# Spacing of the indirect row scatters and gathers on the GpSimd queue in the mixture-of-experts stages, with its scratch column buffer

A Trainium2 kernel in raw Bass, reviewed for correctness before it was run.

## The reference

~~~python
import numpy as np
import jax
import jax.numpy as jnp
def _softmax(x, axis=-1):
    return jax.nn.softmax(x, axis=axis)
def _gelu(x):
    return jax.nn.gelu(x, approximate=True)
def _silu(x):
    return jax.nn.silu(x)
def _sigmoid(x):
    return jax.nn.sigmoid(x)
def _layernorm(x, axis=-1, eps=1e-05):
    m = jnp.mean(x, axis=axis, keepdims=True)
    v = jnp.var(x, axis=axis, keepdims=True)
    return (x - m) / jnp.sqrt(v + eps)
def _scatter_add(tgt, idx, src, axis=0):
    return tgt.at[idx].add(src)
def _segment_sum(src, seg, n):
    return jax.ops.segment_sum(src, seg, n)
kernel_name = 'mk_macaron_d1_jaxref_r4_f7536b'
def setup_inputs(seed: int=0):
    np.random.seed(seed)
    _w = jnp.asarray
    def _L0_attn_setup():
        import jax, jax.numpy as jnp
        import numpy as np
        D_MODEL = 256
        D_STATE = 64
        D_HEAD = 64
        N_HEADS = 16
        D_INNER = D_HEAD * N_HEADS
        K = 4
        BATCH = 4
        SEQ = 1024
        LN_EPS = 1e-05
        def _ssd_scan(xh, Bm, Cm, A_param):
            A_disc = jnp.exp(-jnp.exp(A_param))
            def step(h, inp):
                x_t, B_t, C_t = inp
                h = h * A_disc + B_t[:, None, None, :] * x_t[..., None]
                y_t = jnp.einsum('bhdn,bn->bhd', h, C_t)
                return (h, y_t)
            b = xh.shape[0]
            h0 = jnp.zeros((b, N_HEADS, D_HEAD, D_STATE), xh.dtype)
            xs = (jnp.swapaxes(xh, 0, 1), jnp.swapaxes(Bm, 0, 1), jnp.swapaxes(Cm, 0, 1))
            _, ys = jax.lax.scan(step, h0, xs)
            return jnp.swapaxes(ys, 0, 1)
        key = jax.random.key(seed)
        k0, k1, k2, k3, k4 = jax.random.split(key, 5)
        x = jax.random.normal(k0, (BATCH, SEQ, D_MODEL), jnp.float32)
        in_proj_w = jax.random.normal(k1, (2 * D_INNER + 2 * D_STATE, D_MODEL), jnp.float32) / np.sqrt(D_MODEL).astype(np.float32)
        conv_w = jax.random.normal(k2, (D_INNER, 1, K), jnp.float32) * 0.5
        conv_b = jax.random.normal(k3, (D_INNER,), jnp.float32) * 0.1
        A_param = jnp.broadcast_to(-jnp.log(jnp.arange(1, D_STATE + 1, dtype=jnp.float32))[None, None, :], (N_HEADS, D_HEAD, D_STATE))
        ln_w = jnp.ones((D_INNER,), jnp.float32)
        ln_b = jnp.zeros((D_INNER,), jnp.float32)
        out_proj_w = jax.random.normal(k4, (D_MODEL, D_INNER), jnp.float32) / np.sqrt(D_INNER).astype(np.float32)
        return {'x': x, 'in_proj_w': in_proj_w, 'conv_w': conv_w, 'conv_b': conv_b, 'A_param': A_param, 'ln_w': ln_w, 'ln_b': ln_b, 'out_proj_w': out_proj_w}
    _L0_attn_in = _L0_attn_setup()
    def _L0_ffn_setup():
        import jax, jax.numpy as jnp
        import numpy as np
        B, S, H = (1, 512, 256)
        E, K = (16, 4)
        G, TG = (4, 2)
        I_MOE = 128
        N_SH = 2
        SCALE = 2.5
        def _mlp(x, gw, uw, dw):
            return jax.nn.silu(x @ gw.T) * (x @ uw.T) @ dw.T
        def _route(x2d, router_weight, e_bias):
            T = x2d.shape[0]
            scores = jax.nn.sigmoid(x2d @ router_weight.T)
            sc = scores + e_bias[None, :]
            group_scores = jnp.sum(jax.lax.top_k(sc.reshape(T, G, E // G), 2)[0], axis=-1)
            _, gidx = jax.lax.top_k(group_scores, TG)
            gmask = jnp.zeros((T, G), sc.dtype).at[jnp.arange(T)[:, None], gidx].set(1.0)
            smask = jnp.repeat(gmask, E // G, axis=1)
            masked = jnp.where(smask > 0, sc, 0.0)
            _, tidx = jax.lax.top_k(masked, K)
            tw = jnp.take_along_axis(scores, tidx, axis=1)
            tw = tw / (jnp.sum(tw, axis=-1, keepdims=True) + 1e-20)
            tw = tw * SCALE
            return (tidx, tw)
        def _moe_forward(hidden_states, router_weight, e_bias, gate_w, up_w, down_w, sh_gate_w, sh_up_w, sh_down_w):
            orig_shape = hidden_states.shape
            x = hidden_states.reshape(-1, H)
            T = x.shape[0]
            tidx, tw = _route(x, router_weight, e_bias)
            g = jnp.einsum('th,eih->tei', x, gate_w)
            u = jnp.einsum('th,eih->tei', x, up_w)
            h = jax.nn.silu(g) * u
            yo = jnp.einsum('tei,ehi->teh', h, down_w)
            combine = jnp.zeros((T, E), tw.dtype).at[jnp.arange(T)[:, None], tidx].add(tw)
            routed = jnp.einsum('te,teh->th', combine, yo)
            shared = _mlp(hidden_states.reshape(-1, H), sh_gate_w, sh_up_w, sh_down_w)
            return (routed + shared).reshape(orig_shape)
        key = jax.random.key(seed)
        ks = jax.random.split(key, 9)
        s = 0.02
        return {'hidden_states': jax.random.normal(ks[0], (B, S, H), jnp.float32), 'router_weight': jax.random.normal(ks[1], (E, H), jnp.float32) * s, 'e_bias': jnp.zeros((E,), jnp.float32), 'gate_w': jax.random.normal(ks[2], (E, I_MOE, H), jnp.float32) * s, 'up_w': jax.random.normal(ks[3], (E, I_MOE, H), jnp.float32) * s, 'down_w': jax.random.normal(ks[4], (E, H, I_MOE), jnp.float32) * s, 'sh_gate_w': jax.random.normal(ks[5], (N_SH * I_MOE, H), jnp.float32) * s, 'sh_up_w': jax.random.normal(ks[6], (N_SH * I_MOE, H), jnp.float32) * s, 'sh_down_w': jax.random.normal(ks[7], (H, N_SH * I_MOE), jnp.float32) * s}
    _L0_ffn_in = _L0_ffn_setup()
    _d = {'L0_attn_x': _L0_attn_in['x'], 'L0_attn_in_proj_w': _L0_attn_in['in_proj_w'], 'L0_attn_conv_w': _L0_attn_in['conv_w'], 'L0_attn_conv_b': _L0_attn_in['conv_b'], 'L0_attn_A_param': _L0_attn_in['A_param'], 'L0_attn_ln_w': _L0_attn_in['ln_w'], 'L0_attn_ln_b': _L0_attn_in['ln_b'], 'L0_attn_out_proj_w': _L0_attn_in['out_proj_w'], 'L0_ffn_router_weight': _L0_ffn_in['router_weight'], 'L0_ffn_e_bias': _L0_ffn_in['e_bias'], 'L0_ffn_gate_w': _L0_ffn_in['gate_w'], 'L0_ffn_up_w': _L0_ffn_in['up_w'], 'L0_ffn_down_w': _L0_ffn_in['down_w'], 'L0_ffn_sh_gate_w': _L0_ffn_in['sh_gate_w'], 'L0_ffn_sh_up_w': _L0_ffn_in['sh_up_w'], 'L0_ffn_sh_down_w': _L0_ffn_in['sh_down_w']}
    _x0 = _d['L0_attn_x']
    _d['L0_attn_x'] = jax.random.normal(jax.random.fold_in(jax.random.key(seed), 1), (4, 1024, 256), dtype=_x0.dtype)
    del _x0
    return _d
def reference(L0_attn_x, L0_attn_in_proj_w, L0_attn_conv_w, L0_attn_conv_b, L0_attn_A_param, L0_attn_ln_w, L0_attn_ln_b, L0_attn_out_proj_w, L0_ffn_router_weight, L0_ffn_e_bias, L0_ffn_gate_w, L0_ffn_up_w, L0_ffn_down_w, L0_ffn_sh_gate_w, L0_ffn_sh_up_w, L0_ffn_sh_down_w):
    def _L0_attn_ref(x, in_proj_w, conv_w, conv_b, A_param, ln_w, ln_b, out_proj_w):
        import jax, jax.numpy as jnp
        import numpy as np
        D_MODEL = 256
        D_STATE = 64
        D_HEAD = 64
        N_HEADS = 16
        D_INNER = D_HEAD * N_HEADS
        K = 4
        BATCH = 4
        SEQ = 1024
        LN_EPS = 1e-05
        def _ssd_scan(xh, Bm, Cm, A_param):
            A_disc = jnp.exp(-jnp.exp(A_param))
            def step(h, inp):
                x_t, B_t, C_t = inp
                h = h * A_disc + B_t[:, None, None, :] * x_t[..., None]
                y_t = jnp.einsum('bhdn,bn->bhd', h, C_t)
                return (h, y_t)
            b = xh.shape[0]
            h0 = jnp.zeros((b, N_HEADS, D_HEAD, D_STATE), xh.dtype)
            xs = (jnp.swapaxes(xh, 0, 1), jnp.swapaxes(Bm, 0, 1), jnp.swapaxes(Cm, 0, 1))
            _, ys = jax.lax.scan(step, h0, xs)
            return jnp.swapaxes(ys, 0, 1)
        b, L, _ = x.shape
        xBC = x @ in_proj_w.T
        xc = xBC[..., :D_INNER]
        z = xBC[..., D_INNER:2 * D_INNER]
        Bm = xBC[..., 2 * D_INNER:2 * D_INNER + D_STATE]
        Cm = xBC[..., 2 * D_INNER + D_STATE:]
        xt = jnp.swapaxes(xc, 1, 2)
        y = jax.lax.conv_general_dilated(xt, conv_w, window_strides=(1,), padding=[(K - 1, 0)], feature_group_count=D_INNER, dimension_numbers=('NCH', 'OIH', 'NCH'))
        xc = jnp.swapaxes(y + conv_b[None, :, None], 1, 2)
        xc = jax.nn.silu(xc)
        xh = xc.reshape(b, L, N_HEADS, D_HEAD)
        yssd = _ssd_scan(xh, Bm, Cm, A_param).reshape(b, L, D_INNER)
        yg = yssd * jax.nn.silu(z)
        mu = yg.mean(-1, keepdims=True)
        var = yg.var(-1, keepdims=True)
        yn = (yg - mu) / jnp.sqrt(var + LN_EPS) * ln_w + ln_b
        return yn @ out_proj_w.T
    def _L0_ffn_ref(hidden_states, router_weight, e_bias, gate_w, up_w, down_w, sh_gate_w, sh_up_w, sh_down_w):
        import jax, jax.numpy as jnp
        import numpy as np
        B, S, H = (1, 512, 256)
        E, K = (16, 4)
        G, TG = (4, 2)
        I_MOE = 128
        N_SH = 2
        SCALE = 2.5
        def _mlp(x, gw, uw, dw):
            return jax.nn.silu(x @ gw.T) * (x @ uw.T) @ dw.T
        def _route(x2d, router_weight, e_bias):
            T = x2d.shape[0]
            scores = jax.nn.sigmoid(x2d @ router_weight.T)
            sc = scores + e_bias[None, :]
            group_scores = jnp.sum(jax.lax.top_k(sc.reshape(T, G, E // G), 2)[0], axis=-1)
            _, gidx = jax.lax.top_k(group_scores, TG)
            gmask = jnp.zeros((T, G), sc.dtype).at[jnp.arange(T)[:, None], gidx].set(1.0)
            smask = jnp.repeat(gmask, E // G, axis=1)
            masked = jnp.where(smask > 0, sc, 0.0)
            _, tidx = jax.lax.top_k(masked, K)
            tw = jnp.take_along_axis(scores, tidx, axis=1)
            tw = tw / (jnp.sum(tw, axis=-1, keepdims=True) + 1e-20)
            tw = tw * SCALE
            return (tidx, tw)
        def _moe_forward(hidden_states, router_weight, e_bias, gate_w, up_w, down_w, sh_gate_w, sh_up_w, sh_down_w):
            orig_shape = hidden_states.shape
            x = hidden_states.reshape(-1, H)
            T = x.shape[0]
            tidx, tw = _route(x, router_weight, e_bias)
            g = jnp.einsum('th,eih->tei', x, gate_w)
            u = jnp.einsum('th,eih->tei', x, up_w)
            h = jax.nn.silu(g) * u
            yo = jnp.einsum('tei,ehi->teh', h, down_w)
            combine = jnp.zeros((T, E), tw.dtype).at[jnp.arange(T)[:, None], tidx].add(tw)
            routed = jnp.einsum('te,teh->th', combine, yo)
            shared = _mlp(hidden_states.reshape(-1, H), sh_gate_w, sh_up_w, sh_down_w)
            return (routed + shared).reshape(orig_shape)
        return _moe_forward(hidden_states, router_weight, e_bias, gate_w, up_w, down_w, sh_gate_w, sh_up_w, sh_down_w)
    x = L0_attn_x
    x = x + 0.5 * _L0_ffn_ref(_layernorm(x, axis=-1), L0_ffn_router_weight, L0_ffn_e_bias, L0_ffn_gate_w, L0_ffn_up_w, L0_ffn_down_w, L0_ffn_sh_gate_w, L0_ffn_sh_up_w, L0_ffn_sh_down_w)
    x = x + _L0_attn_ref(_layernorm(x, axis=-1), L0_attn_in_proj_w, L0_attn_conv_w, L0_attn_conv_b, L0_attn_A_param, L0_attn_ln_w, L0_attn_ln_b, L0_attn_out_proj_w)
    x = x + 0.5 * _L0_ffn_ref(_layernorm(x, axis=-1), L0_ffn_router_weight, L0_ffn_e_bias, L0_ffn_gate_w, L0_ffn_up_w, L0_ffn_down_w, L0_ffn_sh_gate_w, L0_ffn_sh_up_w, L0_ffn_sh_down_w)
    return x
_drawn_inputs = setup_inputs
def setup_inputs(seed=0):
    import zlib
    import numpy as np
    out = dict(_drawn_inputs(seed))
    spreads = {'L0_attn_ln_w': (1.0, 0.2), 'L0_attn_ln_b': (0.0, 0.1), 'L0_ffn_e_bias': (0.0, 0.52)}
    factors = {'L0_ffn_router_weight': 8.0,
     'L0_ffn_gate_w': 4.041,
     'L0_ffn_up_w': 4.003,
     'L0_ffn_down_w': 4.011,
     'L0_ffn_sh_gate_w': 3.55,
     'L0_ffn_sh_up_w': 3.536,
     'L0_ffn_sh_down_w': 3.525}
    for name, (base, spread) in spreads.items():
        noise = np.random.default_rng([zlib.crc32(name.encode()), seed]).standard_normal(out[name].shape)
        drawn = base * np.exp(spread * noise) if base else spread * noise
        out[name] = jnp.asarray(drawn.astype(out[name].dtype))
    for name, factor in factors.items():
        out[name] = (out[name] * factor).astype(out[name].dtype)
    return out
~~~

## The kernel before

This version passed the check below.

Parts that the change does not touch are left out, as marked.

~~~python
from contextlib import ExitStack
from dataclasses import dataclass, field
import math
import concourse.bass as bass
from concourse import mybir
P = 128
D = 256
KT = D // P
TOK = 4096
TILE = 512
SUB = TILE // P
NT = TOK // TILE
E = 16
SH = 2
NU = SH + E
GROUPS = 4
EPG = E // GROUPS
NB = TOK // P
GT = (3, 3, 2)
NG = len(GT)
TILE0 = [sum(GT[0:g]) for g in range(NG)]
GB = [SUB * n for n in GT]
GMAX = max(GB)
NP = NB // 2
PAIR0 = [2 * t for t in TILE0]
PAD = E * (P - 1)
BLOCKS = [sum(GB[0:g + 1]) for g in range(NG)]
TILES = -(-((4 * TOK + PAD + (E - 4) * (P - 1)) // P) // 4) * 4
READY = [(4 * P * n - PAD) // P // 4 * 4 for n in BLOCKS[0:-1]] + [TILES]
USED = [-(-((4 * P * n + PAD) // P) // 4) * 4 for n in BLOCKS[0:-1]] + [TILES]
TILE_AT = [0] + READY[0:-1]
RP = [(b - a) // 2 for a, b in zip(TILE_AT, READY)]
XQ = 4
YO = 4
GBUF = 4
REST_SCATTER = (0, 0, 0)
REST_GATHER = (0, 0, 0)
PIECES_W = [(0, SH), (SH, SH + 6), (SH + 6, SH + 11), (SH + 11, NU)]
FIRST_NORMALIZE = {("route", 5): 3, ("both", 6): 4, ("both", 8): 5, ("shared", 2): 6, ("shared", 3): 7}
SECOND_NORMALIZE = {("route", 1): 2, ("shared", 2): 3, ("both", 6): 4, ("both", 8): 5, ("route", 10): 6, ("shared", 4): 7}
HEAD = 7
START = HEAD - 1
AHEAD = 2
TURN_H = 2
DOWN_ROUTED = 4
DOWN_SHARED = 3
COMBINE = 4
DIRECT = 3
PER = 6
WORDS = [(2 * n + PER - 1) // PER for n in RP]
LOGITS = ((0, 0), (1, 0), (0, 2 * P))
ROUND = 12582912.0
SENTINEL = -3.0e38
TAKEN = -2.0e38
LN_EPS = 1e-5
DI = 1024
CT = DI // P
NST = 64
HALF = P // 2
TAPS = 4
BATCH = 4
PAIRS = DI // 2
COL_Z, COL_BC, COL_CB = DI, 2 * DI, 2 * DI + P
NCOL = 2 * DI + 2 * P
MAX_RATE = 1.25
F32 = mybir.dt.float32
F32R = mybir.dt.float32r
U32 = mybir.dt.uint32
I32 = mybir.dt.int32
ALU = mybir.AluOpType
ACT = mybir.ActivationFunctionType
AX = mybir.AxisListType
def pairs_of_tiles(eng, body):
    for par in range(2):
        body(par, par)
    with eng.Fori(1, NT // 2 - 1) as i:
        for par in range(2):
            body(i * 2 + par, par)
    for par in range(2):
        body(NT - 2 + par, par)
def more(t, ahead):
    return not isinstance(t, int) or t + ahead < NT
def ffn_events(fresh):
    for r in range(0, 6):
        yield "route", r
    for r in range(0, 2 if fresh else 4):
        yield "shared", r
    for r in range(6, 10):
        yield "both", r
    for r in range(10, 12):
        yield "route", r
    if fresh:
        for r in range(2, 4):
            yield "shared", r
    else:
        yield "shared", 4
    for r in range(12, 16):
        yield "route", r
    if fresh:
        yield "shared", 4
    yield "shared", 5
    if fresh:
        for r in (10, 11):
            yield "shared", r
    for g in range(NG):
        for i in range(RP[g]):
            yield "routed", (g, i)
        if g == 0 and not fresh:
            for r in (10, 11):
                yield "shared", r
    for r in (12, 13, 14, 15):
        yield "shared", r
UNITS_OF = {"route": 0, "both": SH, "shared": SH, "routed": 1}
@dataclass
class Slot:
    event: int
    first: bool
    last: bool
    unit: int | None = None
    turns: list = field(default_factory=list)
    turn_h: int | None = None
    down: int | None = None
class Slots:
    def __init__(self, events):
        self.events = events
        self.slots, self.first, self.of_unit, self.units, self.of_output = [], {}, [], [], []
        outputs = [(kind, n) for kind, n in events if kind != "route"]
        for k in range(START, len(events)):
            kind, n = events[k]
            self.first[k] = len(self.slots)
            for u in range(max(1, UNITS_OF[kind])):
                slot = Slot(k, u == 0, u + 1 >= UNITS_OF[kind])
                if UNITS_OF[kind]:
                    slot.unit = len(self.units)
                    self.units.append((kind, n, u))
                    self.of_unit.append(len(self.slots))
                self.slots.append(slot)
        self.count = len(self.slots)
        for k in range(START + 1, len(events)):
            self.slots[self.turned_in(k)].turns.append(k)
        done = [s for s in self.slots if s.unit is not None and s.last]
        for yy, slot in enumerate(done):
            routed = self.units[slot.unit][0] == "routed"
            if routed:
                self.slots[self.of_unit[slot.unit] + TURN_H].turn_h = slot.unit
            at = self.of_unit[slot.unit] + (DOWN_ROUTED if routed else DOWN_SHARED)
            if at >= self.count:
                at = len(self.slots)
                self.slots.append(Slot(len(events), False, False))
            self.slots[at].down = yy
            self.of_output.append(slot.unit)
    def turned_in(self, k):
        return max(self.first[k] - AHEAD, 0)
    def routed_before(self, j):
        return sum(kind == "routed" for kind, _, _ in self.units[0:j])
    def of_pair(self, n):
        return [self.of_unit[j] for j, (kind, _, _) in enumerate(self.units) if kind == "routed"][n]
    def combine(self, g, b):
        return self.of_pair(USED[g] // 2 - 1) + DOWN_ROUTED + COMBINE + 8 * b // 5
    def stored_ahead_of(self, g, b):
        late = [n for n in range(sum(RP)) if self.of_pair(n) + DOWN_ROUTED >= self.combine(g, b) + 1]
        return late[0] if late else sum(RP)
class Places:
    def __init__(self, nc, label, base):
        self.nc, self.label, self.end, self.of = nc, label, base, {}
    def put(self, name, shape, dt=F32, at=None):
        start = self.end if at is None else at
        size = (math.prod(shape[1:]) * 4 + 31) // 32 * 32
        if at is None:
            self.end += size
        self.of[name] = start
        return self.nc.alloc_sbuf_tensor_at(f"{self.label}_{name}", shape, dt, offset=start)
def ffn_stage(nc, whole, consts, label, base, banks, src, dst, scratch, w, shared_sems, nth, spots=None):
    ident, upper, ones_m = consts["ident"], consts["upper"], consts["ones"]
    places = Places(nc, label, base)
    def sb(name, shape, dt=F32):
        return places.put(name, shape, dt, spots and spots[name])
    def sem(name):
        if name not in shared_sems:
            shared_sems[name] = whole.enter_context(nc.semaphore(f"ffn_{name}"))
        return shared_sems[name]
    def sems(name, n):
        return [sem(f"{name}{i}") for i in range(n)]
    xT_ps, gu_ps, hT_ps, y_ps = banks
    fresh = nth == 0
    xT_bank = [xT_ps[:, 0], xT_ps[:, 1]] if fresh else [hT_ps[:, 0], xT_ps[:, 1]]
    hT_bank = [hT_ps[:, 0], hT_ps[:, 1]] if fresh else [hT_ps[:, 1], xT_ps[:, 0]]
    LAST = tuple(("shared", r) for r in (12, 13, 14, 15))
    EVENTS = list(ffn_events(fresh))
    OUTPUTS = [(kind, n) for kind, n in EVENTS if kind != "route"]
    def turned(k):
        return xT_bank[k % 2 if fresh or k >= HEAD else 0]
    wgu = sb("wgu", [P, E, KT, 2 * P])
    wd = sb("wd", [P, E, D])
    xq = sb("xq", [P, XQ, SUB, D])
    yo = sb("yo", [P, YO, TILE])
    xn = sb("xn", [P, NB, D])
    xin = sb("xin", [P, NT, SUB, D])
    gbuf = sb("gbuf", [P, GBUF, 4, D])
    xT = sb("xT", [P, 2, TILE])
    sg = sb("sg", [P, 2, 2 * P])
    h = sb("h", [P, 2, 2 * P])
    hT = sb("hT", [P, 4, 2 * P])
    wgu_sh = sb("wgu_sh", [P, SH, KT, 2 * P])
    wd_sh = sb("wd_sh", [P, SH, D])
    blank = gbuf[:, 0]
    score_of = [sb("score0", [P, GMAX * E]), sb("score1", [P, GMAX * E])]
    sc_of = sb("sc", [P, GMAX * E])
    pmax_of = sb("pmax", [P, GMAX * GROUPS * 2])
    pmin_of = sb("pmin", [P, GMAX * GROUPS * 2])
    top1_of = sb("top1", [P, GMAX * GROUPS])
    mid1_of = sb("mid1", [P, GMAX * GROUPS])
    mid2_of = sb("mid2", [P, GMAX * GROUPS])
    gsum_of = sb("gsum", [P, GMAX * GROUPS])
    grank_of = sb("grank", [P, GMAX * GROUPS])
    beats_of = sb("beats", [P, GMAX * GROUPS])
    gmask_of = sb("gmask", [P, GMAX * GROUPS], U32)
    seek_of = sb("seek", [P, GMAX * (E + 4)])
    found_of = sb("found", [P, GMAX * (E + 4)])
    top8_of = sb("top8", [P, GMAX * 8])
    mask_of = sb("mask", [P, GMAX * E])
    wt_of = sb("wt", [P, GMAX * E])
    tsum_of = sb("tsum", [P, GMAX])
    counts_of = sb("counts", [P, 2 * GMAX * E])
    tot_of = sb("tot", [P, GMAX * E])
    run_of = sb("run", [P, GMAX * E])
    s8_of = sb("s8", [P, GMAX * 8])
    si_of = sb("si", [P, 3 * GMAX * 4], I32)
    wr = sb("wr", [P, KT, E])
    bias = sb("bias", [P, E])
    later = sb("later", [P, GROUPS])
    half_neg = sb("half_neg", [P, SUB])
    idle = sb("idle", [P, 2 * NB])
    bn = sb("bn", [P, SUB, 6])
    mv = sb("mv", [P, NT, SUB, 2])
    var = sb("var", [P, NT, SUB])
    rstd = sb("rstd", [P, NT, SUB])
    nbias = sb("nbias", [P, NT, SUB])
    bounds = sb("bounds", [P, NG * 2 * E])
    sign = sb("sign", [P, NG * 2 * E])
    sizes = sb("sizes", [P, 2 * E])
    starts = sb("starts", [P, 2 * E])
    open_at, open_end, space, rest_of, limit, jump, leap = (sb(n, [P, E]) for n in
                                                            "open_at open_end space rest_of limit jump leap".split())
    seg_long, seg_short = sb("seg_long", [P, E, GB[0]]), sb("seg_short", [P, E, GB[2]])
    seg = [seg_long, seg_long, seg_short]
    rows = [sb(f"rows{g}", [P, GB[g], 4], U32) for g in range(NG)]
    w4 = [sb(f"w4_{g}", [P, GB[g], 4]) for g in range(NG)]
    e_of = sb("e_of", [P, 1])
    words = [sb(f"words{g}", [1, WORDS[g]], I32) for g in range(NG)]
    small_in = sem("small_in")
    w_in = sems("w_in", len(PIECES_W))
    init_done = sem("init_done")
    filled = sems("filled", NG)
    x_in = sems("x_in", NT)
    q_in = sems("q_in", XQ)
    var_ready = sem("var_ready")
    rstd_ready = sem("rstd_ready")
    nbias_ready = sem("nbias_ready")
    xn_ready = sem("xn_ready")
    xT_in_psum = sem("xT_in_psum")
    xT_ready = sem("xT_ready")
    logits_in_psum = sem("logits_in_psum")
    score_ready = sem("score_ready")
    mask_ready = sem("mask_ready")
    counts_in_psum = sem("counts_in_psum")
    counts_copied = sem("counts_copied")
    rows_ready = sem("rows_ready")
    weights_ready = sem("weights_ready")
    e_ready = sem("e_ready")
    words_in_psum = sem("words_in_psum")
    words_ready = sem("words_ready")
    scattered = sems("scattered", NG)
    slot_done = sem("slot_done")
    silu_done = sem("silu_done")
    gated = sem("gated")
    hT_copied = sem("hT_copied")
    part_out = sem("part_out")
    y_out = sem("y_out")
    yo_stored = sems("yo_stored", YO)
    gathered = sems("gathered", GBUF)
    combined = sem("combined")
    stored = sems("stored", NT)
    chain = sem("chain")
    xg, yg = scratch["xg"], scratch["yg"]
    src_v = src.rearrange("(t p s) d -> t p s d", p=P, s=SUB)
    dst_v = dst.rearrange("(t p s) d -> t p s d", p=P, s=SUB)
    xg_v, yg_v = (a.rearrange("(q p s) d -> q p s d", p=P, s=SUB) for a in (xg, yg))
    at_event = {e: k for k, e in enumerate(EVENTS)}
    FILL = [0] + [n // 4 for n in USED]
    FINAL = [("shared", 14), ("shared", 15)]
    ROUTES = [(k, n) for k, (kind, n) in enumerate(EVENTS) if kind in ("route", "both")]
    COUNT_AT = [("shared", 0) if fresh else ("route", 5), ("route", 15), ("routed", (0, 5))]
    PACK_AT = [("both", 6) if fresh else ("shared", 3), ("shared", 5) if fresh else ("routed", (0, 1)), ("routed", (0, 11))]
    shifted = DIRECT if fresh else 0
    def group_of_pair(r):
        return max(g for g in range(NG) if PAIR0[g] <= r)
    def routed_before(g):
        return sum(RP[0:g])
    def routed_pair(n):
        g = max(g for g in range(NG) if routed_before(g) <= n)
        return g, n - routed_before(g)
    def outputs_before(kinds, yy):
        return sum(kind in kinds for kind, _ in OUTPUTS[0:yy])
    SLOTS = Slots(EVENTS)
    UNITS = SLOTS.units
    def after_event(k):
        return START if k < START else k + 1
    def sync(sp, other):
        def load_weights(piece):
            a, b = PIECES_W[piece]
            to_gu, to_d = (wgu_sh, wd_sh) if piece == 0 else (wgu[:, a - SH:b - SH], wd[:, a - SH:b - SH])
            sp.dma_start(to_gu.rearrange("p n k c -> p n (k c)"), w["gate_up"][:, a:b, :]).then_inc(w_in[piece], 16)
            sp.dma_start(to_d[:], w["down"][:, a:b, :]).then_inc(w_in[piece], 16)
        def fill(g):
            for q in range(FILL[g], FILL[g + 1]):
                sp.dma_start(xg_v[q], blank).then_inc(filled[g], 16)
        def load_quad(load):
            for g in range(NG):
                if 2 * load == routed_before(g):
                    sp.wait_ge(scattered[g], 16 * 4 * GB[g] * (nth + 1))
            if load >= XQ:
                sp.wait_ge(slot_done, SLOTS.turned_in(at_event["routed", routed_pair(2 * (load - XQ) + 1)]) + 1)
            sp.dma_start(xq[:, load % XQ], xg_v[load]).then_inc(q_in[load % XQ], 16)
        def store_y(n):
            sp.wait_ge(y_out, n + 1)
            sp.dma_start(yg_v[n // 2][:, 2 * (n % 2):2 * (n % 2) + 2, :],
                         yo[:, n % YO, :].rearrange("p (s d) -> p s d", s=2)).then_inc(yo_stored[n % YO], 16)
        def store_tile(t):
            sp.wait_ge(combined, SUB * (t + 1))
            sp.dma_start(dst_v[t], xin[:, t]).then_inc(stored[t], 16)
        sp.dma_start(wr[:], w["router"]).then_inc(small_in, 16)
        sp.dma_start(bias[:], w["e_bias"].partition_broadcast(P)).then_inc(small_in, 16)
        def load_tiles(ts):
            for t in ts:
                sp.dma_start(xin[:, t], src_v[t]).then_inc(x_in[t], 16)
        if fresh:
            load_tiles(range(NT))
            load_weights(0)
        else:
            load_tiles(range(4))
            load_weights(0)
            yield
            load_tiles(range(4, NT - 1))
            yield
            load_tiles((NT - 1,))
        next(other, None)
        if fresh:
            sp.wait_ge(init_done, 5)
            fill(0)
        for piece in range(1, len(PIECES_W)):
            load_weights(piece)
        if fresh:
            fill(1)
            fill(2)
        pairs = sum(RP)
        early = (DOWN_ROUTED + AHEAD) // 2
        for q in range(XQ + early):
            load_quad(q)
        ahead = [SLOTS.stored_ahead_of(group_of_pair(2 * t), SUB * (t + 1) - 1 - 2 * PAIR0[group_of_pair(2 * t)])
                 for t in range(TILE0[NG - 1])]
        for n in range(pairs):
            store_y(n)
            if n % 2 == 0 and XQ + early + n // 2 < pairs // 2:
                load_quad(XQ + early + n // 2)
            for t in range(TILE0[NG - 1]):
                if ahead[t] == n:
                    store_tile(t)
            if n == pairs - 16:
                next(other, None)
        next(other, None)
        for t in range(NT):
            if t >= TILE0[NG - 1] or ahead[t] == pairs:
                store_tile(t)
        for t in range(NT):
            sp.wait_ge(stored[t], 16)
    def gpsimd(pool, other):
        G = nc.gpsimd
        pool.wait_ge(consts["ready"], consts["count"])
        G.memset(half_neg[:], -0.5).then_inc(init_done, 1)
        G.memset(seg_long[:], 1.0).then_inc(init_done, 1)
        G.memset(seg_short[:], 1.0).then_inc(init_done, 1)
        G.memset(sign[:], 1.0).then_inc(init_done, 1)
        pool.wait_ge(init_done, 4)
        if fresh:
            G.memset(blank, 0.0).then_inc(init_done, 1)
        G.memset(seg_long[:, :, 0:1], 0.0).then_inc(init_done, 1)
        G.memset(seg_short[:, :, 0:1], 0.0).then_inc(init_done, 1)
        G.memset(sign[:, E - 1::E], 1.0 - E).then_inc(init_done, 1)
        pool.wait_ge(init_done, 7 + fresh)
        yield
        def rstd_of(t):
            pool.wait_ge(var_ready, t + 1)
            G.tensor_tensor(rstd[:, t], var[:, t], half_neg[:], ALU.pow).then_inc(rstd_ready, 1)
        rests = [0]
        def rest():
            G.tensor_tensor(idle[:, rests[0]:rests[0] + 1], ones_m[:, 0:1], half_neg[:, 0:1], ALU.pow)
            rests[0] += 1
        def scatter(g, b):
            if REST_SCATTER[g] and b and b % REST_SCATTER[g] == 0:
                rest()
            for k in range(4):
                G.indirect_dma_start(xg[0:USED[g] * P, :], bass.IndirectOffsetOnAxis(ap=rows[g][:, b, k:k + 1], axis=0),
                                     xn[:, SUB * TILE0[g] + b, :], None, bounds_check=USED[g] * P - 1,
                                     oob_is_err=False).then_inc(scattered[g], 16)
        def scatter_group(g):
            pool.wait_ge(rows_ready, g + 1)
            if fresh:
                pool.wait_ge(filled[g], 16 * (FILL[g + 1] - FILL[g]))
            for b in range(GB[g]):
                scatter(g, b)
                if fresh and g == 0 and b < 4:
                    rstd_of(4 + b)
                if not fresh and g == 0 and b in (1, 2, 4, 6):
                    rstd_of({1: 4, 2: 5, 4: 6, 6: 7}[b])
        def gather_group(g):
            upto = USED[g] // 2
            for s in range(YO):
                pool.wait_ge(yo_stored[s], 16 * len(range(s, upto, YO)))
            for b in range(GB[g]):
                n = SUB * TILE0[g] + b
                if n >= GBUF:
                    pool.wait_ge(combined, n - GBUF + 1)
                if REST_GATHER[g] and b and b % REST_GATHER[g] == 0:
                    rest()
                for k in range(4):
                    G.indirect_dma_start(gbuf[:, n % GBUF, k, :], None, yg[0:USED[g] * P, :],
                                         bass.IndirectOffsetOnAxis(ap=rows[g][:, b, k:k + 1], axis=0),
                                         bounds_check=USED[g] * P - 1,
                                         oob_is_err=False).then_inc(gathered[n % GBUF], 16)
                if g == NG - 1 and b in (2, 3, 4):
                    next(other, None)
        if fresh:
            for t in range(4):
                rstd_of(t)
        else:
            for t in range(4):
                rstd_of(t)
                yield
        next(other, None)
        scatter_group(0)
        next(other, None)
        scatter_group(1)
        scatter_group(2)
        next(other, None)
        gather_group(0)
        gather_group(1)
        next(other, None)
        gather_group(2)
    def scalar(act, other):
        A = nc.scalar
        def normalize(t):
            act.wait_ge(x_in[t], 16)
            act.wait_ge(nbias_ready, t + 1 - shifted)
            for s in range(SUB):
                A.activation(xn[:, t * SUB + s, :], xin[:, t, s, :], ACT.Identity, bias=nbias[:, t, s:s + 1],
                             scale=rstd[:, t, s:s + 1]).then_inc(xn_ready, 1)
        def take_xT(k):
            if k <= START:
                act.wait_ge(xT_in_psum, k + 1)
            A.copy(xT[:, k % 2], turned(k)).then_inc(xT_ready, 1)
        def squash(g):
            if g == 0:
                act.wait_ge(logits_in_psum, 2 * GT[0])
            if g == 2:
                act.wait_ge(weights_ready, 1)
            bank, col = LOGITS[g]
            A.activation(score_of[g % 2][:, 0:GB[g] * E], hT_bank[bank][:, col:col + GB[g] * E],
                         ACT.Sigmoid).then_inc(score_ready, 1)
        def silu(j):
            if UNITS[j][0] == "routed":
                A.activation(sg[:, j % 2, :].rearrange("p (s i) -> p s i", s=2),
                             gu_ps[:, j % 2].rearrange("p (s c) -> p s c", s=2)[:, :, 0:P], ACT.Silu).then_inc(silu_done, 1)
            else:
                A.activation(sg[:, j % 2, :], gu_ps[:, j % 2, 0:2 * P], ACT.Silu).then_inc(silu_done, 1)
        def take_y(yy):
            n = SLOTS.routed_before(SLOTS.of_output[yy])
            if n >= YO:
                act.wait_ge(yo_stored[n % YO], 16 * (n // YO))
            A.copy(yo[:, n % YO, :], y_ps[:, yy % 2]).then_inc(y_out, 1)
        if fresh:
            act.wait_ge(init_done, 1)
            A.activation(sg[:, 0, 0:SUB], half_neg[:], ACT.Sigmoid)
            yield
        else:
            normalize(0)
            yield
        take_xT(0)
        yield
        if fresh:
            yield
        for k, (kind, n) in enumerate(EVENTS[0:START]):
            if fresh and n == 5:
                squash(0)
            take_xT(k + 1)
            if not fresh:
                yield
            if not fresh and n == 5:
                squash(0)
                yield
            if fresh and (kind, n) in FIRST_NORMALIZE:
                normalize(FIRST_NORMALIZE[kind, n])
            if n < 2 and not fresh:
                normalize(n + 1)
                yield
            if not fresh and (kind, n) in SECOND_NORMALIZE and n != 1:
                normalize(SECOND_NORMALIZE[kind, n])
        for s, slot in enumerate(SLOTS.slots):
            event = EVENTS[slot.event] if slot.event < len(EVENTS) else None
            if slot.first:
                if event in (("shared", 4), ("routed", (0, 0))):
                    next(other, None)
                if fresh and event in FIRST_NORMALIZE:
                    normalize(FIRST_NORMALIZE[event])
            act.wait_ge(slot_done, s + 1)
            if slot.unit is not None:
                silu(slot.unit)
            for k in slot.turns:
                take_xT(k)
            if slot.down is not None and OUTPUTS[slot.down][0] == "routed":
                take_y(slot.down)
            if slot.last:
                if event == ("route", 11):
                    squash(1)
                if event == ("route", 15):
                    squash(2)
                if not fresh and event in SECOND_NORMALIZE:
                    normalize(SECOND_NORMALIZE[event])
                if event in LAST:
                    next(other, None)
    def vector(dve, other):
        V = nc.vector
        links = [0]
        def link(ins):
            links[0] += 1
            ins.then_inc(chain, 1)
            dve.wait_ge(chain, links[0])
        def new_chain():
            dve.sem_clear(chain)
            links[0] = 0
        def statistics(t):
            new_chain()
            dve.wait_ge(x_in[t], 16)
            for s in range(SUB):
                link(V.bn_stats(bn[:, s, :], xin[:, t, s, :]))
            for s in range(SUB):
                link(V.bn_aggr(mv[:, t, s, :], bn[:, s, :]))
            V.tensor_scalar(var[:, t], mv[:, t, :, 1], LN_EPS, None, ALU.add).then_inc(var_ready, 1)
        def shift_of(t):
            dve.wait_ge(rstd_ready, t + 1)
            V.scalar_tensor_tensor(out=nbias[:, t], in0=mv[:, t, :, 0], scalar=-1.0, in1=rstd[:, t],
                                   op0=ALU.mult, op1=ALU.mult).then_inc(nbias_ready, 1)
        def normalize(t):
            dve.wait_ge(rstd_ready, t + 1)
            for s in range(SUB):
                V.tensor_scalar(xn[:, t * SUB + s, :], xin[:, t, s, :], mv[:, t, s, 0:1], rstd[:, t, s:s + 1],
                                ALU.subtract, ALU.mult).then_inc(xn_ready, 1)
        def by_block(tile, g, c):
            return tile[:, 0:GB[g] * c].rearrange("p (s c) -> p s c", c=c)
        def by_group(tile, g):
            return tile[:, 0:GB[g] * E].rearrange("p (s g c) -> p s g c", g=GROUPS, c=EPG)
        def pair_of(tile, g):
            return tile[:, 0:GB[g] * GROUPS * 2].rearrange("p (s g c) -> p s g c", g=GROUPS, c=2)
        def route_group_sums(g):
            new_chain()
            dve.wait_ge(score_ready, g + 1)
            v, pmax, pmin = by_group(sc_of, g), pair_of(pmax_of, g), pair_of(pmin_of, g)
            top1, mid1, mid2, gsum = (by_block(a, g, GROUPS) for a in (top1_of, mid1_of, mid2_of, gsum_of))
            link(V.tensor_tensor(by_block(sc_of, g, E), by_block(score_of[g % 2], g, E),
                                 bias[:].unsqueeze(1).broadcast_to([P, GB[g], E]), ALU.add))
            link(V.tensor_tensor(pmax, v[:, :, :, 0:EPG:2], v[:, :, :, 1:EPG:2], ALU.max))
            link(V.tensor_tensor(pmin, v[:, :, :, 0:EPG:2], v[:, :, :, 1:EPG:2], ALU.min))
            link(V.tensor_tensor(top1, pmax[:, :, :, 0], pmax[:, :, :, 1], ALU.max))
            link(V.tensor_tensor(mid1, pmax[:, :, :, 0], pmax[:, :, :, 1], ALU.min))
            link(V.tensor_tensor(mid2, pmin[:, :, :, 0], pmin[:, :, :, 1], ALU.max))
            link(V.tensor_tensor(mid1, mid1, mid2, ALU.max))
            link(V.tensor_tensor(gsum, top1, mid1, ALU.add))
        def route_group_ranks(g):
            new_chain()
            gsum, grank, beats, gmask = (by_block(a, g, GROUPS) for a in (gsum_of, grank_of, beats_of, gmask_of))
            seek = by_block(seek_of, g, E + 4)
            link(V.tensor_copy(grank, later[:].unsqueeze(1).broadcast_to([P, GB[g], GROUPS])))
            for d in range(1, GROUPS):
                m = GROUPS - d
                link(V.tensor_tensor(beats[:, :, 0:m], gsum[:, :, 0:m], gsum[:, :, d:], ALU.is_ge))
                link(V.tensor_tensor(grank[:, :, d:], grank[:, :, d:], beats[:, :, 0:m], ALU.add))
                link(V.tensor_tensor(grank[:, :, 0:m], grank[:, :, 0:m], beats[:, :, 0:m], ALU.subtract))
            link(V.tensor_scalar(gmask, grank, 2.0, None, ALU.is_lt))
            link(V.memset(seek[:, :, 0:E], 0.0))
            link(V.copy_predicated(seek[:, :, 0:E].rearrange("p s (g c) -> p s g c", c=EPG),
                                   gmask.unsqueeze(3).broadcast_to([P, GB[g], GROUPS, EPG]), by_group(sc_of, g)))
        def route_top_experts(g):
            new_chain()
            seek, found, top8 = by_block(seek_of, g, E + 4), by_block(found_of, g, E + 4), by_block(top8_of, g, 8)
            for s in range(GB[g]):
                ins = V.max(top8[:, s, :], seek[:, s, :])
            link(ins)
            link(V.memset(top8[:, :, 4:8], SENTINEL))
            for s in range(GB[g]):
                ins = V.match_replace(found[:, s, :], top8[:, s, :], seek[:, s, :], TAKEN)
            link(ins)
            V.tensor_tensor(by_block(mask_of, g, E), found[:, :, 0:E], seek[:, :, 0:E],
                            ALU.not_equal).then_inc(mask_ready, 1)
        def copy_counts(g, k):
            dve.wait_ge(counts_in_psum, g + 1)
            V.tensor_copy(counts_of[:, 0:2 * GB[g] * E], turned(k)[:, 0:2 * GB[g] * E]).then_inc(counts_copied, 1)
            dve.wait_ge(counts_copied, g + 1)
        def place_bases(g):
            new_chain()
            tot = tot_of[:, 0:E * GB[g]].rearrange("p (e s) -> p e s", e=E)
            run = run_of[:, 0:E * GB[g]].rearrange("p (e s) -> p e s", e=E)
            total = counts_of[:, GB[g] * E:2 * GB[g] * E].rearrange("p (s e) -> p e s", e=E)
            link(V.tensor_copy(tot, total))
            link(V.tensor_tensor_scan(run.rearrange("p e s -> p (e s)"), seg[g][:].rearrange("p e s -> p (e s)"),
                                      tot.rearrange("p e s -> p (e s)"), 0.0, ALU.mult, ALU.add))
            n = run[:, :, GB[g] - 1]
            full, part, ends = sizes[:, 0:E], sizes[:, E:2 * E], bounds[:, 2 * E * g:2 * E * (g + 1)]
            new = n if g == 0 else space[:]
            if g:
                link(V.tensor_tensor(space[:], n, space[:], ALU.subtract))
                link(V.tensor_scalar(space[:], space[:], 0.0, None, ALU.max))
            link(V.tensor_scalar(full, new, 1.0 / P, -63.5 / P, ALU.mult, ALU.add))
            link(V.tensor_scalar(full, full, ROUND, None, ALU.add))
            link(V.tensor_scalar(full, full, -ROUND, None, ALU.add))
            link(V.scalar_tensor_tensor(out=rest_of[:], in0=full, scalar=-float(P), in1=new, op0=ALU.mult, op1=ALU.add))
            link(V.tensor_scalar(part, rest_of[:], 0.0, None, ALU.is_gt))
            link(V.tensor_tensor_scan(ends, ones_m[:, 0:2 * E], sizes[:],
                                      bounds[:, 2 * E * g - 1:2 * E * g] if g else 0.0, ALU.mult, ALU.add))
            link(V.tensor_tensor(starts[:], ends, sizes[:], ALU.subtract))
            V.tensor_tensor(leap[:], starts[:, E:2 * E], ends[:, 0:E], ALU.subtract)
            if g == 0:
# ... lines 632 to 725 left out
        def combine(g, b):
# ... lines 727 to 729 left out
            dve.wait_ge(part_out, outputs_before(("both", "shared"), [m for _, m in OUTPUTS].index(r)) + 1)
            dve.wait_ge(gathered[n % GBUF], 64 * (nth * NB // GBUF + n // GBUF + 1))
            for k in range(4):
                ins = V.scalar_tensor_tensor(out=xin[:, n // SUB, n % SUB, :], in0=gbuf[:, n % GBUF, k, :],
# ... lines 734 to 900 left out
    def tensor(pe, other):
        T = nc.tensor
# ... lines 903 to 1056 left out
def attn_stage(nc, whole, consts, label, first, banks, src, dst, scratch, w, used):
# ... lines 1058 to 1062 left out
    def sem(name):
        return whole.enter_context(nc.semaphore(f"{label}_{name}"))
    xu_ps, zy_ps, mm_ps, y_ps = banks
    K = 1024
# ... lines 1067 to 1078 left out
    S = sb("S", [P, DI], F32, "xin", 20 * K)
# ... lines 1080 to 1143 left out
    HALF_COL = NCOL // 2
    PIECES = [(HALF_COL, NCOL), (0, HALF_COL)]
    SPLIT = [(0, 3 * P), (3 * P, HALF_COL)]
# ... lines 1147 to 1151 left out
    INIT_P = 16
# ... lines 1153 to 1249 left out
    def gpsimd(pool, after_it):
# ... lines 1251 to 1258 left out
        G = nc.gpsimd
# ... lines 1260 to 1386 left out
    def scalar(act, after_it):
        A = nc.scalar
# ... lines 1389 to 1562 left out
    def vector(dve, after_it):
        V = nc.vector
# ... lines 1565 to 1998 left out
def second_spots(first, attn):
    K = 1024
# ... lines 2001 to 2019 left out
def program(nc, x, in_proj, out_proj, conv_w, conv_b, ln_w, ln_b, A, A_pairs, gate_up, down, router, e_bias, out):
    def scratch(name, shape):
        return nc.dram_tensor(name, shape, F32, kind="Internal").ap()
# ... lines 2023 to 2026 left out
    with ExitStack() as whole:
        def const(name, shape):
            return whole.enter_context(nc.sbuf_tensor(name, shape, F32))
        ident, upper, ones = const("ident", [P, P]), const("upper", [P, P]), const("ones", [P, P])
        row_no, nibble = const("row_no", [P, NG]), const("nibble", [P, max(WORDS)])
        ready = whole.enter_context(nc.semaphore("ident_ready"))
# ... lines 2033 to 2055 left out
        banks = [whole.enter_context(nc.psum_tensor(f"ps{i}", [P, 2, TILE], F32)) for i in range(4)]
# ... lines 2057 to 2087 left out
def kernel(**inputs):
# ... lines 2089 to 2103 left out
    arrays = dict(
# ... lines 2105 to 2111 left out
        A=i[attn + "A_param"].reshape(DI, NST),
# ... lines 2113 to 2120 left out
    for name, a in arrays.items():
        data[f"in_{name}"] = np.ascontiguousarray(a)
        args.append(nc.dram_tensor(f"in_{name}", a.shape, mybir.dt.from_np(a.dtype), kind="ExternalInput").ap())
    args.append(nc.dram_tensor("out", (TOK, D), F32, kind="ExternalOutput").ap())
# ... lines 2125 to 2128 left out
~~~

## The change

The two feed-forward stages issue many indirect DMAs from the GpSimd queue: four per block to scatter normalized rows to expert order, and four per block to gather expert outputs back. The change places one tiny GpSimd operation after every second indirect DMA, so the descriptor work is issued in pairs with a short pause between them. It replaces the per-group tuning tuples, which were all zero, with this fixed pattern. The scratch buffer `idle` grows so that every pause in a stage writes its own column.

~~~diff
--- before.py
+++ after.py
@@ -32,10 +32,9 @@
 RP = [(b - a) // 2 for a, b in zip(TILE_AT, READY)]
 XQ = 4
 YO = 4
 GBUF = 4
-REST_SCATTER = (0, 0, 0)
-REST_GATHER = (0, 0, 0)
+RESTS = 4 * NB
 PIECES_W = [(0, SH), (SH, SH + 6), (SH + 6, SH + 11), (SH + 11, NU)]
 FIRST_NORMALIZE = {("route", 5): 3, ("both", 6): 4, ("both", 8): 5, ("shared", 2): 6, ("shared", 3): 7}
 SECOND_NORMALIZE = {("route", 1): 2, ("shared", 2): 3, ("both", 6): 4, ("both", 8): 5, ("route", 10): 6, ("shared", 4): 7}
 HEAD = 7
@@ -229,9 +228,9 @@
     wr = sb("wr", [P, KT, E])
     bias = sb("bias", [P, E])
     later = sb("later", [P, GROUPS])
     half_neg = sb("half_neg", [P, SUB])
-    idle = sb("idle", [P, 2 * NB])
+    idle = sb("idle", [P, RESTS])
     bn = sb("bn", [P, SUB, 6])
     mv = sb("mv", [P, NT, SUB, 2])
     var = sb("var", [P, NT, SUB])
     rstd = sb("rstd", [P, NT, SUB])
@@ -396,14 +395,14 @@
         def rest():
             G.tensor_tensor(idle[:, rests[0]:rests[0] + 1], ones_m[:, 0:1], half_neg[:, 0:1], ALU.pow)
             rests[0] += 1
         def scatter(g, b):
-            if REST_SCATTER[g] and b and b % REST_SCATTER[g] == 0:
-                rest()
             for k in range(4):
                 G.indirect_dma_start(xg[0:USED[g] * P, :], bass.IndirectOffsetOnAxis(ap=rows[g][:, b, k:k + 1], axis=0),
                                      xn[:, SUB * TILE0[g] + b, :], None, bounds_check=USED[g] * P - 1,
                                      oob_is_err=False).then_inc(scattered[g], 16)
+                if k % 2:
+                    rest()
         def scatter_group(g):
             pool.wait_ge(rows_ready, g + 1)
             if fresh:
                 pool.wait_ge(filled[g], 16 * (FILL[g + 1] - FILL[g]))
@@ -420,15 +419,15 @@
             for b in range(GB[g]):
                 n = SUB * TILE0[g] + b
                 if n >= GBUF:
                     pool.wait_ge(combined, n - GBUF + 1)
-                if REST_GATHER[g] and b and b % REST_GATHER[g] == 0:
-                    rest()
                 for k in range(4):
                     G.indirect_dma_start(gbuf[:, n % GBUF, k, :], None, yg[0:USED[g] * P, :],
                                          bass.IndirectOffsetOnAxis(ap=rows[g][:, b, k:k + 1], axis=0),
                                          bounds_check=USED[g] * P - 1,
                                          oob_is_err=False).then_inc(gathered[n % GBUF], 16)
+                    if k % 2:
+                        rest()
                 if g == NG - 1 and b in (2, 3, 4):
                     next(other, None)
         if fresh:
             for t in range(4):
~~~

## The check

The check is the build for the chip, then a run in the instruction-level simulator with its race detector on. The run must end, and the outputs must be finite and agree with the reference within bounds. The ways it can end:

A. it passes
B. a data race: two accesses to the same memory (SBUF, PSUM or DRAM) that nothing orders, a PSUM bank conflict among them
C. a semaphore race: a wait that different increments can meet, or an increment or clear that is not ordered with a wait and can change what the wait sees
D. deadlock or hang: instructions wait on each other for ever, whether the build finds the cycle, the simulator stops, or the run times out
E. NaN or inf turns up in an output or on the way
F. wrong values: finite, but they differ from the reference by more than the check allows
G. a read of memory that was never written or still holds another tile's data, or an access out of bounds
H. the build refuses the kernel: no space, an operand or instruction that the hardware rules do not allow, or a check of the builder such as low-precision accumulation
I. the chip stops the program with an error

## The review, before the run

What is new at run time is `rest()`. The old tuples were `(0, 0, 0)`, so `rest()` was never emitted and `idle` was never written. The new lines therefore add writes to `idle`, and reads of `ones_m` and `half_neg` later in the stage than before.

**Column count.** `GB` is [12, 12, 8], 32 blocks in all. `if k % 2: rest()` fires for k = 1 and k = 3, so scatter makes 64 rests and gather makes 64, or 128 per stage. `RESTS = 4 * NB` is 128, so the last slice is `idle[:, 127:128]`, which is in bounds. `rests = [0]` is local to the `gpsimd` generator and starts afresh in each stage. No column is written twice within a stage. The old 64 columns would have overflowed, and the resize covers that.

**Operands.** `ones_m` is guarded by `pool.wait_ge(consts["ready"], consts["count"])`. `half_neg` is written by a Pool memset whose increment is waited for by `pool.wait_ge(init_done, 4)`, before any rest. That closes the hazard the Trainium skill describes in "GPSIMD Engine Reference", that consecutive Pool instructions are not a barrier. `rstd_of` already uses the same op, `ALU.pow`, on the same engine. The value is 1 ** -0.5 = 1, which is finite, and nothing shown reads `idle`.

**Semaphores.** `rest()` has no `then_inc` and no wait. The counts on `scattered[g]` (16 * 4 * `GB[g]` per stage) and `gathered` (64 per block) are unchanged. Reuse of `gbuf` still hangs on `pool.wait_ge(combined, n - GBUF + 1)`. No wait edge is added, so no new cycle can form. The rests only delay the queue.

**DMA data.** The rests touch none of `rows`, `xn`, `xg`, `yg` or `gbuf`. Arithmetic is unchanged.

**Space.** Summing the `sb` calls in order gives 187,200 bytes per partition through `idle` and about 191,900 at the end of the stage. That is 256 bytes more than before. The named constants add roughly 1.7 KB. The sum is near 193.6 KB, against about 208 KiB usable according to the Trainium skill's "SBUF — State Buffer". The shift of later buffers is 256 bytes, a multiple of the 32-byte rounding. Only attention buffers placed after the stage's end could push past the limit, and those lines are not shown.

**Least trusted place: lifetimes of `idle` and `half_neg`.** Attention tensors are laid over first-stage memory, as `sb("S", [P, DI], F32, "xin", 20 * K)` shows. Attention code is interleaved into the last gather by `if g == NG - 1 and b in (2, 3, 4): next(other, None)`.

Before the change, the last read of `half_neg` was `rstd_of(7)` during scatter 0, and `idle` had no accesses. Now both are live until the last gather block. An attention tensor laid over either one and written by another engine in the ffn tail would race with a rest that signals nothing.

The layout argues against that. Both sit past the routing scratch, beside `bn`, `mv`, `var` and `rstd`. `S` is anchored to `xin`, which is placed before `idle`, so it does not shift. The old code kept a column buffer and hooks for rests, which suggests the layout was drawn with them alive.

In the second stage, `second_spots` supplies only start addresses. A hard-coded 256-byte gap after `idle` would let columns 64 to 127 overwrite a neighbour. Offsets taken from `first.of` would be safe.

Across stages, a second-stage write to the same columns comes after the second stage's `init_done` waits. Those waits follow later Pool instructions that do signal, so in-order completion covers the earlier rests.

Chances: A 0.75, B 0.11, C 0.01, D 0.02, E 0.01, F 0.03, G 0.02, H 0.04, I 0.01.

Forecast: A

## The result

The version passed the check. It also gave the right result on a Trainium2 chip.

## An earlier try

An earlier version of this change failed with a data race:

~~~text
RaceCondition: Single-core race (core 0)
WRITE(f1_idle_131) without proper synchronization with prior op WRITE(f1_idle_131) which is Pool instruction #85, but this WRITE is only synchronized with Pool instructions through #83.
Prior Instruction I-2115 :  PL Memset out=[dt.float32@f1_idle_131_set+16:[[64, 128], [1, 1]]] mode=Const constant=0 
Current Instruction I-2375 :  PL Memset out=[dt.float32@f1_idle_131_set+16:[[64, 128], [1, 1]]] mode=Const constant=0 
~~~

From that version to this one:

~~~diff
--- before.py
+++ after.py
@@ -27,19 +27,19 @@
 BLOCKS = [sum(GB[0:g + 1]) for g in range(NG)]
 TILES = -(-((4 * TOK + PAD + (E - 4) * (P - 1)) // P) // 4) * 4
 READY = [(4 * P * n - PAD) // P // 4 * 4 for n in BLOCKS[0:-1]] + [TILES]
 USED = [-(-((4 * P * n + PAD) // P) // 4) * 4 for n in BLOCKS[0:-1]] + [TILES]
 TILE_AT = [0] + READY[0:-1]
 RP = [(b - a) // 2 for a, b in zip(TILE_AT, READY)]
 XQ = 4
 YO = 4
 GBUF = 4
-RESTS = 2 * NB
+RESTS = 4 * NB
 PIECES_W = [(0, SH), (SH, SH + 6), (SH + 6, SH + 11), (SH + 11, NU)]
 FIRST_NORMALIZE = {("route", 5): 3, ("both", 6): 4, ("both", 8): 5, ("shared", 2): 6, ("shared", 3): 7}
 SECOND_NORMALIZE = {("route", 1): 2, ("shared", 2): 3, ("both", 6): 4, ("both", 8): 5, ("route", 10): 6, ("shared", 4): 7}
 HEAD = 7
 START = HEAD - 1
 AHEAD = 2
 TURN_H = 2
 DOWN_ROUTED = 4
 DOWN_SHARED = 3
@@ -387,27 +387,27 @@
         G.memset(seg_short[:, :, 0:1], 0.0).then_inc(init_done, 1)
         G.memset(sign[:, E - 1::E], 1.0 - E).then_inc(init_done, 1)
         pool.wait_ge(init_done, 7 + fresh)
         yield
         def rstd_of(t):
             pool.wait_ge(var_ready, t + 1)
             G.tensor_tensor(rstd[:, t], var[:, t], half_neg[:], ALU.pow).then_inc(rstd_ready, 1)
         rests = [0]
         def rest():
-            c = rests[0] % RESTS
-            G.memset(idle[:, c:c + 1], 0.0)
+            G.tensor_tensor(idle[:, rests[0]:rests[0] + 1], ones_m[:, 0:1], half_neg[:, 0:1], ALU.pow)
             rests[0] += 1
         def scatter(g, b):
             for k in range(4):
                 G.indirect_dma_start(xg[0:USED[g] * P, :], bass.IndirectOffsetOnAxis(ap=rows[g][:, b, k:k + 1], axis=0),
                                      xn[:, SUB * TILE0[g] + b, :], None, bounds_check=USED[g] * P - 1,
                                      oob_is_err=False).then_inc(scattered[g], 16)
-                rest()
+                if k % 2:
+                    rest()
         def scatter_group(g):
             pool.wait_ge(rows_ready, g + 1)
             if fresh:
                 pool.wait_ge(filled[g], 16 * (FILL[g + 1] - FILL[g]))
             for b in range(GB[g]):
                 scatter(g, b)
                 if fresh and g == 0 and b < 4:
                     rstd_of(4 + b)
                 if not fresh and g == 0 and b in (1, 2, 4, 6):
@@ -419,19 +419,20 @@
             for b in range(GB[g]):
                 n = SUB * TILE0[g] + b
                 if n >= GBUF:
                     pool.wait_ge(combined, n - GBUF + 1)
                 for k in range(4):
                     G.indirect_dma_start(gbuf[:, n % GBUF, k, :], None, yg[0:USED[g] * P, :],
                                          bass.IndirectOffsetOnAxis(ap=rows[g][:, b, k:k + 1], axis=0),
                                          bounds_check=USED[g] * P - 1,
                                          oob_is_err=False).then_inc(gathered[n % GBUF], 16)
-                    rest()
+                    if k % 2:
+                        rest()
                 if g == NG - 1 and b in (2, 3, 4):
                     next(other, None)
         if fresh:
             for t in range(4):
                 rstd_of(t)
         else:
             for t in range(4):
                 rstd_of(t)
                 yield
~~~

## Which parts matter

Each of these was run through the same check:

- the change without its part at lines 233 to 233 (from `idle = sb("idle", [P, 2 * NB])`) of the kernel before: was refused by the build ("IndexError: slice (Some(64), Some(65), None) for dimension 1 is out of range [0, 64] for [128, 64] /   line 2065, in all_stages: for _ in f1[name](eng, middle): /   line 445, in gpsimd: gather_group(0)")

## Why

The change adds one kind of instruction, `rest()`. It gains no `then_inc` and no wait, so the counts on `scattered[g]`, `gathered` and `combined` are as they were. The risk lies in the memory that the rests touch.

**One write per column.** `GB` is [12, 12, 8], 32 blocks. `if k % 2:` gives two rests per block in `scatter` and two in `gather_group`, so 64 + 64 = 128 per stage. `RESTS = 4 * NB` is 128, and `idle[:, rests[0]:rests[0] + 1]` runs through columns 0 to 127 once each.

The run with the old size shows how tight this is. Scatter uses columns 0 to 63, and the first gather rest asks for `Some(64), Some(65)` of `[0, 64]`. The build refuses it inside `gather_group(0)`.

**Why a column must not be used again.** The earlier try had 64 columns, `c = rests[0] % RESTS` and a rest after every indirect DMA: 256 rests, four writes per column. It failed as a data race between two Pool memsets of one column. Program order on the one engine was not accepted as an order: the second write was "only synchronized with Pool instructions through #83", while the first was #85.

The numbers fit the code if the printed offset 16 counts elements, as the step 64 does, and `f1` is the fresh stage. Rests 0 to 15 belong to blocks 0 to 3, and `rstd_of(4 + b)` after block 3 is the last `rstd_ready` increment there. Rest 16 is the first of block 4, one indirect DMA later. So #83 would be `rstd_of(7)`, #84 that DMA and #85 the rest. Columns 0 to 15 could be rewritten safely, because a later Pool instruction had signalled and been waited for. From column 16 on, the only increments shown in the scatters are those of the indirect DMAs, which mark the end of a transfer; no Pool compute instruction shown there signals. This reading is an inference; the message names no trip.

The present version still has rests that signal nothing. Within a stage no later rest writes the same bytes, so the race of the earlier try cannot arise there; where the second stage's `idle` lies is set by `second_spots`, which is left out.

**Inputs of the rest.** `half_neg` is written by a Pool memset with an increment, and `pool.wait_ge(init_done, 4)` precedes every rest. `ones_m` is behind `pool.wait_ge(consts["ready"], consts["count"])`. Both inputs and the output start at partition 0. The value is 1 to the power -0.5, which is finite, and no shown line reads `idle`.

**Lifetime past the scatter.** `idle` and `half_neg` are now used until the last gather block, while `next(other, None)` lets attention code in at blocks 2, 3 and 4 of the last group. An attention tensor over either range, written by another engine without a wait, would race. The pass with the race detector on says this did not happen. The lines that place those tensors, and `second_spots`, are left out, so which order or which address closes it cannot be quoted.

**Small slips, not run.** Without `if k % 2:` there would be 256 rests against 128 columns, and the index would run out in group 0's gather. A modulo put back with fewer than 128 columns would bring back repeated writes.

**Not settled.** The step from the earlier try changed the operation, the number of rests, the number of columns and the indexing together. The message points at the repeated write; nothing shown says that `memset` in place of `tensor_tensor` mattered. Nor does anything show whether the pauses save time.

## On a chip

This version also gave the right result on a Trainium2 chip, so correctness was tried there for that run. A simulator pass leaves open whether the rests space the descriptor work as intended; nothing shown measures it. That a `tensor_tensor` on GpSimd with SBUF inputs can wait for, or hold up, a VectorE instruction over the shared port is stated in the Trainium skill's page "SBUF — State Buffer", and this costs time, not values.

## The review in hindsight

The forecast was right. The deciding step was the count: 128 rests per stage against `RESTS = 4 * NB`, with "No column is written twice within a stage." The earlier try failed on exactly that point, and the run without the resize failed at column 64, as "The old 64 columns would have overflowed" says.

The review also noted that `rest()` has no `then_inc`, and used this to clear the semaphore counts and to worry about attention tensors. For writes to the same columns across stages it relied on later Pool instructions that do signal. It did not say that, within a stage and with no signal waited for, a second write of the same column by Pool itself would be reported as a race. The single-use indexing avoids that without adding a signal and a wait.

The place it trusted least, the lifetimes of `idle` and `half_neg`, was closed only by likelihood ("The layout argues against that"). The lines needed are left out, and the weight left on B was fair.

## What to carry to other kernels

When filler instructions that signal nothing are added to a queue, count them over every loop and compare the count with the number of scratch slots they write. A slot used again by the same engine can still be reported as a race if no wait covers its first write, as the earlier try's two Pool memsets showed; one slot per instruction avoids that repeated write. Change the size and the count together: the old size alone was enough for the build to refuse the kernel.
